# Batched sixteen-head cross-attention with residual addition and layer normalization

A Trainium2 kernel in raw Bass, and a series of changes to it. Each change is traced through the code, then its result is given.

A prologue transposes and splits the weights and the first batch into fp16 high and low halves. Each loop iteration then runs 32 steps for one batch, with four units of four heads, while tasks prepare the next batch and project the previous one. The tensor engine makes scores, transposes, projections and attention sums in PSUM; the scalar engine computes the exponentials and the high halves; the vector engine takes row maxima, saves tasks and normalizes; gpsimd sums probabilities and finishes the layer norm; sync issues the DMAs. In the loop, task results alternate between two PSUM banks of `ps_task`, and `v` has two buffers chosen by batch parity. Counting semaphores order everything: `task_ready` and `task_saved` count tasks made and saved, `top_ready` counts row maxima, and `y_ready` and `stored` order the output.

## The inputs

The reference program's inputs, by name, type and shape:

~~~text
x: float32 [8, 224, 512]
ctx_1024: float32 [8, 750, 512]
L0_xattn_Wq: float32 [512, 512]
L0_xattn_bq: float32 [512]
L0_xattn_Wk: float32 [512, 512]
L0_xattn_bk: float32 [512]
L0_xattn_Wv: float32 [512, 512]
L0_xattn_bv: float32 [512]
L0_xattn_Wo: float32 [512, 512]
L0_xattn_bo: float32 [512]
L0_xattn_gamma: float32 [512]
L0_xattn_beta: float32 [512]
~~~

## The kernel

This version passes the check below.

~~~python
from contextlib import ExitStack
import concourse.bass as bass
from concourse import mybir
F32 = mybir.dt.float32
F16 = mybir.dt.float16
ALU = mybir.AluOpType
ACT = mybir.ActivationFunctionType
AX = mybir.AxisListType
WSCALE = 16.0
DMA = 16
def build(nc, x, ctx_tokens, Wq, bq, Wk, bk, Wv, bv, Wo, bo, gamma, beta, out):
    B, NQ, D = x.shape
    NK = ctx_tokens.shape[1]
    HEADS = 16
    DK = D // HEADS
    P = 128
    DT = D // P
    QP = NQ // 2
    KT = 6
    KP = NK // KT
    KH = NK // 2
    HG = P // DK
    UNITS = HEADS // HG
    UNIT = 2 * HG
    STEPS = UNIT * UNITS
    LAST = B - 1
    SCORE_SCALE = 1.0 / (WSCALE * WSCALE * float(DK) ** 0.5)
    SPLIT_ROWS = ((0, 0), (1, 0), (0, 1))
    STACK_ROWS = DK * len(SPLIT_ROWS)
    STACK_DMAS = 4
    CTX_PARTS = (slice(0, 112), slice(112, KP))
    BANK_COLS = 512
    RING = 2
    PIECES = 3 * HG
    WARM_UP = 8
    MAX_SCALE = 1024.0
    NU = B * UNITS
    VECTOR_HEADS = (HG * (NU - 1) - 2, HG * (NU - 1) - 1)
    assert QP * 2 == NQ and KP * KT == NK and UNITS % 2 == 0 and STACK_ROWS + HG <= P and KT == 6
    VISIT = 1
    OWN = {0: ("K", 2, 1), 3: ("K", 3, 1), 4: ("Q", 2), 5: ("V", 3), 7: ("V", 4), 8: ("Q", 3), 11: ("V", 5)}
    NEXT = {2: ("ctxT", 0), 6: ("ctxT", 1), 10: ("ctxT", 2), 12: ("xT", 0), 13: ("K", 0, 0), 14: ("ctxT", 3), 15: ("V", 0),
            16: ("ctxT", 4), 19: ("K", 1, 0), 20: ("ctxT", 5), 22: ("V", 1), 23: ("xT", 1), 24: ("K", 0, 1), 26: ("Q", 0),
            27: ("V", 2), 28: ("Q", 1), 29: ("K", 1, 1), 30: ("K", 2, 0), 31: ("K", 3, 0)}
    OUTPUT = {18: ("O", 0), 21: ("O", 1)}
    TASK_BANKS = 2
    VISIT_BANK = VISIT % TASK_BANKS
    EARLY_V = [t[1] for t in NEXT.values() if t[0] == "V"]
    assert OWN.keys() | NEXT.keys() | OUTPUT.keys() == {s for s in range(STEPS) if s % UNIT != VISIT} and UNIT % TASK_BANKS == 0
    assert not OWN.keys() & NEXT.keys() and not (OWN.keys() | NEXT.keys()) & OUTPUT.keys()
    O_STEPS = sorted(OUTPUT)
    STAGES = {**{("attend", k): (2, VISIT) for k in range(KT)}, "sum_keys": (2, VISIT), "copy": (2, 2), ("invert", 0): (2, 3),
              ("invert", 1): (2, 4), "scale": (2, 5), "high": (2, 6), "low": (2, 7)}
    TAIL = {NU - 2: {**{("attend", k): max(k, 1) for k in range(KT)}, "sum_keys": 5, "copy": 6, ("invert", 0): 7, ("invert", 1): 8,
                     "scale": 9, "high": 10, "low": 10},
            NU - 1: {"copy": 11, ("invert", 0): 12, ("invert", 1): 13, "scale": 14, "high": 15, "low": 16}}
    HIGH_STEP, LOW_STEP = STAGES["high"][1], STAGES["low"][1]
    SUM_STEPS = ((1, 4, 0), (1, 5, 1), (1, 7, 2), (2, 0, 3))
    assert UNIT + LOW_STEP < O_STEPS[0] and O_STEPS[1] < 2 * UNIT + HIGH_STEP
    STEP_OF = {t: s for s, t in {**OWN, **NEXT, **OUTPUT}.items()}
    SPLIT_KINDS = ("ctxT", "xT", "K", "Q", "W")
    prologue = ([("xT", 0), ("xT", 1)] + [("ctxT", i) for i in range(3)] + [("W", "k", k) for k in range(DT)]
                + [("ctxT", i) for i in range(3, KT)] + [("K", 0, 0), ("W", "q", 0), ("W", "q", 1), ("K", 0, 1),
                   ("W", "q", 2), ("W", "q", 3), ("K", 1, 0), ("Q", 0), ("W", "v", 0), ("W", "v", 1), ("W", "v", 2), ("W", "v", 3),
                   ("K", 1, 1), ("W", "o", 0), ("W", "o", 1), ("W", "o", 2), ("W", "o", 3), ("Q", 1), ("K", 2, 0), ("V", 0), ("K", 3, 0), ("V", 1), ("V", 2)])
    PRO = len(prologue)
    PRO_BIASES = prologue.index(("K", 0, 0))
    def tasks_of(b):
        known = isinstance(b, int)
        found = dict(OWN) if not known or b < B else {}
        found.update(NEXT if not known or b < LAST else {})
        found.update(OUTPUT if not known or b > 0 else {})
        return found
    def is_last(u):
        return isinstance(u, int) and u == NU - 1
    def vector_sums(n):
        return isinstance(n, int) and n in VECTOR_HEADS
    def sums_on_gpsimd(n):
        return n - sum(i < n for i in VECTOR_HEADS) if isinstance(n, int) else n
    def has_next(b):
        return NEXT.items() <= tasks_of(b).items()
    def has_output(b):
        return OUTPUT.items() <= tasks_of(b).items()
    def iteration_tasks(b):
        found, splits = {}, 0
        for place, (s, t) in enumerate(sorted(tasks_of(b).items())):
            found[s] = (t, place, splits)
            splits += t[0] in SPLIT_KINDS
        return found
    def tasks_before(b):
        if isinstance(b, int):
            return PRO + sum(len(tasks_of(i)) for i in range(b))
        return PRO - len(OUTPUT) + (len(OWN) + len(NEXT) + len(OUTPUT)) * b
    def splits_before(b):
        return len([t for t in prologue if t[0] in SPLIT_KINDS]) + len([t for t in {**OWN, **NEXT}.values() if t[0] in SPLIT_KINDS]) * b
    def inputs_of(t):
        if t not in NEXT.values() or t[0] not in "KQV":
            return []
        if t[0] == "V":
            return [("ctxT", t[1])]
        return [("xT", 0), ("xT", 1)] if t[0] == "Q" else [("ctxT", i) for i in range(3 * t[2], 3 * t[2] + 3)]
    def batch_of(t, s, b):
        return b - 1 if s in OUTPUT else b + 1 if s in NEXT else b
    def saved_by(b, step):
        found = sorted(tasks_of(b))
        if step < 0:
            return -1 if step == -2 and not (isinstance(b, int) and b == 0) else 0
        return sum(s <= step for s in found)
    with ExitStack() as stack:
        def sb(name, shape, dt=F32):
            return stack.enter_context(nc.sbuf_tensor(name, shape, dt))
        def psum(name, shape):
            return stack.enter_context(nc.psum_tensor(name, shape, F32))
        def sem(name):
            return stack.enter_context(nc.semaphore(name))
        ps_scores = psum("ps_scores", [P, RING, 2 * BANK_COLS])
        ps_scoresT = psum("ps_scoresT", [P, 2, 512])
        ps_task = psum("ps_task", [P, TASK_BANKS, BANK_COLS])
        ps_attn = ps_task[:, VISIT_BANK]
        score_banks = [ps_scores[:, i, c:c + BANK_COLS] for i in range(RING) for c in (0, BANK_COLS)]
        pro_banks = score_banks + [ps_task[:, i] for i in range(TASK_BANKS)]
        PRO_BANKS = len(pro_banks)
        SUMS = 256
        wT = {w: sb(f"w{w}T", [P, 2, DT, D], F16) for w in "qkvo"}
        ctx_in = sb("ctx_in", [P, KT, D])
        x_in = sb("x_in", [P, 2, D])
        ctxT = sb("ctxT", [P, 2, DT, NK], F16)
        xT = sb("xT", [P, 2, DT, NQ], F16)
        KQ = NK + NQ
        Kc, Qc = slice(0, NK), slice(NK, KQ)
        parts = sb("parts", [P, UNITS, 2, KQ], F16)
        stacks = sb("stacks", [STACK_ROWS + HG, UNITS, HG, KQ], F16)
        v = [sb(f"v{p}", [P, KT, D]) for p in range(2)]
        probsT = sb("probsT", [P, 2, HG, KT, NQ])
        w_in = probsT[:].rearrange("p u h k q -> p (u h k q)")[:, 0:4 * DT * D].rearrange(
            "p (w t d) -> p w t d", w=4, t=DT)
        top = sb("top", [P, 2, HG + P])
        pair_sums = sb("pair_sums", [P, 3, NQ])
        head_sums = sb("head_sums", [P, 2, HG, NQ])
        ones = sb("ones", [P, DK])
        recip = sb("recip", [P, NQ])
        attn_sums = sb("attn_sums", [P, 2, NQ])
        attn = sb("attn", [P, NQ])
        attn_parts = sb("attn_parts", [P, 2, UNITS, NQ], F16)
        resid = sb("resid", [P, 2, D])
        y = sb("y", [P, 2, D])
        stats = sb("stats", [P, 2, 6])
        mean_var = sb("mean_var", [P, 2, 2])
        var_eps = sb("var_eps", [P, 2])
        rstd = sb("rstd", [P, 2])
        eps = sb("eps", [P, 1])
        minus_half = sb("minus_half", [P, 1])
        bias_rows = y[0:3 * DT, 0, 0:P]
        bias16 = {w: sb(f"b{w}16", [P, DT]) for w in "qkv"}
        rows = {n: sb(f"{n}_row", [P, D]) for n in ("gamma", "beta", "bo")}
        ident = sb("ident", [P, P])
        ctx_loaded, x_loaded = [sem(f"ctx_loaded{i}") for i in range(2)], sem("x_loaded")
        w_loaded = {w: sem(f"w{w}_loaded") for w in "qkvo"}
        bias_loaded, rows_loaded, bias_turned = sem("bias_loaded"), sem("rows_loaded"), sem("bias_turned")
        resid_loaded = sem("resid_loaded")
        stacked = [[sem(f"stacked{g}_{h}") for h in range(HG)] for g in range(UNITS)]
        stored = sem("stored")
        scores_ready, maxima_turned, scoresT_ready = sem("scores_ready"), sem("maxima_turned"), sem("scoresT_ready")
        task_ready, attn_ready, sums_ready = sem("task_ready"), sem("attn_ready"), sem("sums_ready")
        maxima_saved, probs_ready, attn_copied = sem("maxima_saved"), sem("probs_ready"), sem("attn_copied")
        high_saved, attn_high_saved = sem("high_saved"), sem("attn_high_saved")
        top_ready, task_saved = sem("top_ready"), sem("task_saved")
        top_zero = sem("top_zero")
        recip_ready, attn_scaled, attn_low_saved = sem("recip_ready"), sem("attn_scaled"), sem("attn_low_saved")
        last_sums_ready, last_scaled, last_ready = sem("last_sums_ready"), sem("last_scaled"), sem("last_ready")
        stats_ready, mean_ready, centered, bias_ready = sem("stats_ready"), sem("mean_ready"), sem("centered"), sem("bias_ready")
        ones_ready, ident_zero, ident_ready = sem("ones_ready"), sem("ident_zero"), sem("ident_ready")
        pick_zero, pick_ready = sem("pick_zero"), sem("pick_ready")
        pair_sums_ready, two_sums_ready, head_sums_ready = sem("pair_sums_ready"), sem("two_sums_ready"), sem("head_sums_ready")
        const_ready, resid_ready, var_eps_ready, rstd_ready = sem("const_ready"), sem("resid_ready"), sem("var_eps_ready"), sem("rstd_ready")
        y_scaled, y_ready = sem("y_scaled"), sem("y_ready")
        def need(eng, s, value):
            if not isinstance(value, int) or value > 0:
                eng.wait_ge(s, value)
        def dram(t, b):
            return t[b] if isinstance(b, int) else t[bass.ds(b, 1)].rearrange("a t d -> (a t) d")
        def batches(eng, iteration):
            iteration(0, 0)
            with eng.Fori(0, (LAST - 2) // 2) as pair:
                iteration(2 * pair + 1, 1)
                iteration(2 * pair + 2, 0)
            for b in (LAST - 2, LAST - 1, LAST, B):
                iteration(b, b % 2)
        def unit_before(b, g, back):
            u = UNITS * b + g - back
            return u if not isinstance(u, int) or 0 <= u < NU else None
        def due(stage, b, s):
            if isinstance(b, int) and b == B:
                return [(u, u % UNITS) for u in TAIL if TAIL[u].get(stage) == s]
            back, at = STAGES[stage]
            u = unit_before(b, s // UNIT, back)
            return [(u, (s // UNIT - back) % UNITS)] if s % UNIT == at and u is not None else []
        def head_and_tiles(u, piece):
            if is_last(u):
                return piece % HG, piece // HG
            return piece // 3, piece % 3
        def has_step(b, s):
            return not isinstance(b, int) or 0 <= STEPS * b + s < STEPS * B
        def task_bank(b, s):
            return ps_task[:, O_STEPS.index(s) if isinstance(b, int) and b == B else s % TASK_BANKS]
        def to_save(b, s):
            at, of = (s - 1, b) if s else (STEPS - 1, b - 1)
            if isinstance(of, int) and of < 0 or at not in tasks_of(of):
                return None
            t, place, splits = iteration_tasks(of)[at]
            return t, tasks_before(of) + place, splits_before(of) + splits, task_bank(of, at), batch_of(t, at, of), at in NEXT
        def visit_before(b, s):
            if isinstance(b, int) and b == B:
                return NU - 2
            at = s - TASK_BANKS
            tasks = tasks_of(b)
            while at >= 0 and at not in tasks and at % UNIT != VISIT:
                at -= TASK_BANKS
            return unit_before(b, at // UNIT, 2) if at >= 0 and at % UNIT == VISIT else None
        def pieces_of(s):
            i = s % UNIT
            return (2 * i - 4, 2 * i - 3) if i >= 2 else ()
        def split_views(t, bank, part):
            kind = t[0]
            if kind == "ctxT":
                i = t[1]
                return ctxT[:, part, :, KP * i:KP * i + KP], bank[:, 0:DT * KP].rearrange("p (k t) -> p k t", k=DT), None
            if kind == "xT":
                i = t[1]
                return xT[:, part, :, QP * i:QP * i + QP], bank[:, 0:DT * QP].rearrange("p (k t) -> p k t", k=DT), None
            if kind == "W":
                return wT[t[1]][:, part, t[2], :], bank[:, :], None
            g = t[1]
            if kind == "K":
                return parts[:, g, part, KH * t[2]:KH * t[2] + KH], bank[:, 0:KH], bias16["k"][:, g:g + 1]
            return parts[:, g, 1 - part, Qc], bank[:, 0:NQ], bias16["q"][:, g:g + 1]
        block = stack.enter_context(nc.Block())
        @block.sync
        def _(sp):
            def load_ctx(b, half):
                tokens = dram(ctx_tokens, b).rearrange("(k p) d -> p k d", p=KP)
                tiles = slice(KT // 2 * half, KT // 2 * half + KT // 2)
                for part in CTX_PARTS:
                    sp.dma_start(ctx_in[part, tiles], tokens[part, tiles]).then_inc(ctx_loaded[half], DMA)
            def load_x(b):
                sp.dma_start(x_in[0:QP], dram(x, b).rearrange("(q p) d -> p q d", p=QP)).then_inc(x_loaded, DMA)
            def load_resid(b):
                sp.dma_start(resid[0:QP], dram(x, b).rearrange("(q p) d -> p q d", p=QP)).then_inc(resid_loaded, DMA)
            def fill_stack(g):
                for h in range(HG):
                    rows_of_h = slice(DK * h, DK * h + DK)
                    for r, (q_part, k_part) in enumerate(SPLIT_ROWS):
                        to = slice(DK * r, DK * r + DK)
                        if q_part != k_part:
                            sp.dma_start(stacks[to, g, h, :], parts[rows_of_h, g, k_part, :]).then_inc(stacked[g][h], DMA)
                        else:
                            sp.dma_start(stacks[to, g, h, Kc], parts[rows_of_h, g, k_part, Kc]).then_inc(stacked[g][h], DMA)
                            sp.dma_start(stacks[to, g, h, Qc], parts[rows_of_h, g, 1 - q_part, Qc]).then_inc(stacked[g][h], DMA)
            def store(b, q):
                sp.dma_start(dram(out, b).rearrange("(q p) d -> p q d", p=QP)[:, q], y[0:QP, q]).then_inc(stored, DMA)
            def load_w(w, W):
                sp.dma_start(w_in[:, "qkvo".index(w)], W.rearrange("(t p) d -> p t d", p=P)).then_inc(w_loaded[w], DMA)
            load_x(0)
            load_ctx(0, 0)
            load_w("k", Wk)
            load_ctx(0, 1)
            for i, v in enumerate((bk, bq, bv)):
                sp.dma_start(bias_rows[DT * i:DT * i + DT], v.rearrange("(t p) -> t p", p=P)).then_inc(bias_loaded, DMA)
            load_w("q", Wq)
            load_w("v", Wv)
            load_w("o", Wo)
            sp.wait_ge(task_saved, prologue.index(("Q", 0)) + 1)
            fill_stack(0)
            for half in range(2):
                load_ctx(1, half)
            load_x(1)
            for name, v in (("gamma", gamma), ("beta", beta), ("bo", bo)):
                sp.dma_start(rows[name][0:QP], v.partition_broadcast(QP)).then_inc(rows_loaded, DMA)
            sp.wait_ge(task_saved, prologue.index(("Q", 1)) + 1)
            fill_stack(1)
            load_resid(0)
            def iteration(b, parity):
                tasks = iteration_tasks(b)
                before = tasks_before(b)
                def after(*kinds):
                    return before + max(tasks[STEP_OF[t]][1] for t in kinds) + 1
                def load_ctx_half(half):
                    sp.wait_ge(task_ready, after(*[("ctxT", KT // 2 * half + i) for i in range(KT // 2)]))
                    load_ctx(b + 2, half)
                def store_half(q):
                    if q == 1 and isinstance(b, int) and b == B:
                        sp.wait_ge(last_ready, 1)
                    else:
                        sp.wait_ge(y_ready, 2 * (b - 1) + q + 1)
                    store(b - 1, q)
                more_loads = has_next(b) and not (isinstance(b, int) and b == LAST - 1)
                if 0 in tasks:
                    for g in (2, 3):
                        sp.wait_ge(task_saved, after(("K", g, 1), ("Q", g)))
                        fill_stack(g)
                if more_loads:
                    for half in range(2):
                        load_ctx_half(half)
                    sp.wait_ge(task_ready, after(("xT", 0), ("xT", 1)))
                    load_x(b + 2)
                if has_output(b):
                    store_half(0)
                if has_next(b):
                    sp.wait_ge(task_saved, after(("K", 0, 0), ("K", 0, 1), ("Q", 0)))
                    fill_stack(0)
                if has_output(b):
                    store_half(1)
                if has_next(b):
                    sp.wait_ge(task_saved, after(("K", 1, 0), ("K", 1, 1), ("Q", 1)))
                    fill_stack(1)
                if has_output(b) and has_step(b, 0):
                    sp.wait_ge(stored, 2 * DMA * b)
                    load_resid(b)
            batches(sp, iteration)
            sp.wait_ge(stored, DMA * 2 * B)
        @block.tensor
        def _(pe):
            def project_output(q, bank, tiles, batch):
                for k in tiles:
                    if k == 0:
                        pe.wait_ge(attn_low_saved, UNITS * batch + UNITS - 1)
                    if k == UNITS - 1:
                        pe.wait_ge(attn_low_saved, UNITS * batch + UNITS)
                    for a, c in ((0, 0), (0, 1), (1, 0)):
                        last = nc.tensor.matmul(bank[0:QP, :], attn_parts[:, a, k, QP * q:QP * q + QP], wT["o"][:, c, k, :],
                                                start=(k == 0 and (a, c) == (0, 0)), stop=(k == UNITS - 1 and (a, c) == (1, 0)))
                return last
            def task(t, n, bank, batch):
                kind = t[0]
                if kind == "ctxT":
                    pe.wait_ge(ctx_loaded[t[1] // (KT // 2)], DMA * len(CTX_PARTS) * (batch + 1))
                    for k in range(DT):
                        last = nc.tensor.transpose(bank[:, KP * k:KP * k + KP], ctx_in[0:KP, t[1], P * k:P * k + P], ident[0:KP, 0:KP])
                elif kind == "xT":
                    pe.wait_ge(x_loaded, DMA * (batch + 1))
                    for k in range(DT):
                        last = nc.tensor.transpose(bank[:, QP * k:QP * k + QP], x_in[0:QP, t[1], P * k:P * k + P], ident[0:QP, 0:QP])
                elif kind == "W":
                    pe.wait_ge(w_loaded[t[1]], DMA)
                    for f in range(DT):
                        last = nc.tensor.transpose(bank[:, P * f:P * f + P], w_in[:, "qkvo".index(t[1]), f, P * t[2]:P * t[2] + P], ident[:])
                elif kind == "O":
                    last = project_output(t[1], bank, range(UNITS), batch)
                else:
                    first, n_mm = True, 3 * DT
                    for k in range(DT):
                        for a, c in ((0, 0), (0, 1), (1, 0)):
                            if kind == "K":
                                g, half = t[1], t[2]
                                dst, lhsT, rhs = bank[:, 0:KH], wT["k"][:, a, k, P * g:P * g + P], ctxT[:, c, k, KH * half:KH * half + KH]
                            elif kind == "Q":
                                g = t[1]
                                dst, lhsT, rhs = bank[:, 0:NQ], wT["q"][:, a, k, P * g:P * g + P], xT[:, c, k, :]
                            else:
                                i = t[1]
                                dst, lhsT, rhs = bank[0:KP, :], ctxT[:, a, k, KP * i:KP * i + KP], wT["v"][:, c, k, :]
                            n_mm -= 1
                            last = nc.tensor.matmul(dst, lhsT, rhs, start=first, stop=(n_mm == 0))
                            first = False
                last.then_inc(task_ready, 1)
            def scores(s, batch):
                g, h, q = s // UNIT, s % UNIT // 2, s % 2
                if q == 0:
                    pe.wait_ge(stacked[g][h], DMA * STACK_DMAS * (batch + 1))
                need(pe, top_ready, STEPS * batch + s - RING + 1)
                for keys in (slice(0, BANK_COLS), slice(BANK_COLS, NK)):
                    last = nc.tensor.matmul(ps_scores[0:QP, s % RING, keys], stacks[0:STACK_ROWS, g, h, NK + QP * q:NK + QP * q + QP],
                                            stacks[0:STACK_ROWS, g, h, keys], start=True, stop=True)
                last.then_inc(scores_ready, 1)
            def turn_maxima(u, g):
                pe.wait_ge(top_ready, UNIT * (u + 1))
                need(pe, probs_ready, PIECES * u - 1)
                for q in range(2):
                    last = nc.tensor.transpose(ps_scoresT[:, 0, QP * q:QP * q + QP], top[0:QP, g % 2, HG * q:HG * q + P],
                                               ident[0:QP, 0:QP])
                last.then_inc(maxima_turned, 1)
            def scores_keymajor(u, g, piece):
                h, j = head_and_tiles(u, piece)
                if piece == 0:
                    pe.wait_ge(maxima_saved, u + 1)
                elif piece == 1:
                    need(pe, probs_ready, PIECES * u)
                else:
                    pe.wait_ge(probs_ready, PIECES * u + piece - 1)
                for i in range(2):
                    k = 2 * j + i
                    last = nc.tensor.matmul(ps_scoresT[0:KP, piece % 2, NQ * i:NQ * i + NQ],
                                            stacks[:, g, h, KP * k:KP * k + KP], stacks[:, g, h, Qc],
                                            start=True, stop=True)
                last.then_inc(scoresT_ready, 1)
            def attend(u, g, k, batch, of_batch):
                if k == 0:
                    pe.wait_ge(probs_ready, PIECES * (u + 1))
                if g == 0 and k not in EARLY_V:
                    place = next(place for t, place, _ in iteration_tasks(batch).values() if t == ("V", k))
                    pe.wait_ge(task_saved, tasks_before(batch) + place + 1)
                for h in range(HG):
                    c = DK * h
                    last = nc.tensor.matmul(ps_attn[c:c + DK, 0:NQ], v[of_batch][0:KP, k, P * g + c:P * g + c + DK],
                                            probsT[0:KP, g % 2, h, k, :], start=(k == 0), stop=(k == KT - 1),
                                            tile_position=(0, c))
                last.then_inc(attn_ready, 1)
            def attend_last(k):
                u, g = NU - 1, UNITS - 1
                pe.wait_ge(probs_ready, PIECES * u + HG * (k // 2 + 1))
                for bank, signal in ((0, attn_ready), (1, sums_ready)):
                    for h in range(HG):
                        c = DK * h
                        last = nc.tensor.matmul(ps_scores[c:c + DK, 0, BANK_COLS * bank:BANK_COLS * bank + NQ],
                                                v[LAST % 2][0:KP, k, P * g + c:P * g + c + DK] if bank == 0 else ones[0:KP, :],
                                                probsT[0:KP, g % 2, h, k, :], start=(k == 0), stop=(k == KT - 1),
                                                tile_position=(0, c))
                    if bank == 0 or k == KT - 1:
                        last.then_inc(signal, 1)
            def sum_keys(u, g):
                pe.wait_ge(head_sums_ready, sums_on_gpsimd(HG * (u + 1)))
                if isinstance(u, int):
                    need(pe, last_sums_ready, sum(n < HG * (u + 1) for n in VECTOR_HEADS))
                for h in range(HG):
                    c = DK * h
                    last = nc.tensor.matmul(ps_attn[c:c + DK, SUMS:SUMS + NQ], ones[0:KP, :], head_sums[0:KP, g % 2, h, :],
                                            start=True, stop=True, tile_position=(0, c))
                last.then_inc(sums_ready, 1)
            pe.wait_ge(ident_ready, 1)
            for _ in range(WARM_UP):
                nc.tensor.matmul(ps_scoresT[:, 0, 0:P], ident[:], ident[:], start=True, stop=True)
            for n, t in enumerate(prologue):
                if n >= PRO_BANKS:
                    pe.wait_ge(task_saved, n - PRO_BANKS + 1)
                if n == PRO_BIASES:
                    pe.wait_ge(bias_loaded, 3 * DMA)
                    nc.tensor.transpose(ps_scoresT[:, 0, 0:3 * DT], bias_rows[:], ident[0:3 * DT, 0:3 * DT]).then_inc(bias_turned, 1)
                if t[0] in "KQ":
                    own = [("xT", 1)] if t[0] == "Q" else [("ctxT", 3 * t[2] + 2)]
                    pe.wait_ge(task_saved, max(prologue.index(i) for i in own + [("W", t[0].lower(), DT - 1)]) + 1)
                task(t, n, pro_banks[n % PRO_BANKS], 0)
            pe.wait_ge(task_saved, max(n for n in range(PRO) if n % PRO_BANKS < len(score_banks)) + 1)
            pe.wait_ge(pick_ready, 1)
            pe.wait_ge(ones_ready, 1)
            scores(0, 0)
            def iteration(b, parity):
                tasks = iteration_tasks(b)
                before = tasks_before(b)
                for s in range(STEPS):
                    g = s // UNIT
                    if has_step(b, s + 1):
                        scores((s + 1) % STEPS, b if s < STEPS - 1 else b + 1)
                    u = unit_before(b, g, 1)
                    if u is not None:
                        if s % UNIT == 0:
                            turn_maxima(u, (g - 1) % UNITS)
                        for piece in pieces_of(s):
                            scores_keymajor(u, (g - 1) % UNITS, piece)
                    if due(("attend", 0), b, s) and not (isinstance(b, int) and b == B):
                        pe.wait_ge(task_saved, before + saved_by(b, s - TASK_BANKS))
                    for k in range(KT):
                        for u, g_u in due(("attend", k), b, s):
                            attend(u, g_u, k, b if g >= 2 else b - 1, parity if g >= 2 else 1 - parity)
                    for u, g_u in due("sum_keys", b, s):
                        sum_keys(u, g_u)
                    if isinstance(b, int) and b == B:
                        for k in range(KT):
                            if s == 4 + k:
                                attend_last(k)
                    if s in tasks:
                        t, place, _ = tasks[s]
                        pe.wait_ge(task_saved, before + max([saved_by(b, s - TASK_BANKS)] + [tasks[STEP_OF[i]][1] + 1 for i in inputs_of(t)]))
                        visited = visit_before(b, s)
                        if visited is not None:
                            pe.wait_ge(attn_copied, visited + 1)
                        if isinstance(b, int) and b == B:
                            project_output(t[1], task_bank(b, s), [UNITS - 1], b - 1).then_inc(task_ready, 1)
                        else:
                            task(t, before + place, task_bank(b, s), batch_of(t, s, b))
                    if isinstance(b, int) and b == B and s == 2 * UNIT - 1:
                        pe.wait_ge(task_saved, before)
                        pe.wait_ge(attn_copied, NU - 1)
                        for at, (t, _, _) in tasks.items():
                            project_output(t[1], task_bank(b, at), range(UNITS - 1), b - 1)
            batches(pe, iteration)
        @block.scalar
        def _(act):
            def high_part(t, n, bank):
                if t[0] not in SPLIT_KINDS:
                    return
                act.wait_ge(task_ready, n + 1)
                dst, src, b16 = split_views(t, bank, 0)
                if b16 is not None:
                    nc.scalar.activation(dst, src, ACT.Identity, bias=b16).then_inc(high_saved, 1)
                else:
                    nc.scalar.activation(dst, src, ACT.Copy, scale=WSCALE if t[0] == "W" else 1.0).then_inc(high_saved, 1)
            def save_maxima(u, g):
                act.wait_ge(maxima_turned, u + 1)
                nc.scalar.activation(stacks[STACK_ROWS:STACK_ROWS + HG, g, :, Qc],
                                     ps_scoresT[0:HG, 0:1, 0:NQ].broadcast_to([HG, HG, NQ]),
                                     ACT.Copy, scale=1.0 / MAX_SCALE).then_inc(maxima_saved, 1)
            def exp(u, g, piece):
                h, j = head_and_tiles(u, piece)
                act.wait_ge(scoresT_ready, PIECES * u + piece + 1)
                if piece == 0:
                    need(act, attn_ready, KT * (u - 1))
                    need(act, pair_sums_ready, HG * (u - 1))
                nc.scalar.activation(probsT[0:KP, g % 2, h, 2 * j:2 * j + 2, :].rearrange("p k q -> p (k q)"),
                                     ps_scoresT[0:KP, piece % 2, 0:2 * NQ], ACT.Exp, scale=SCORE_SCALE).then_inc(probs_ready, 1)
            def copy_attn(u):
                act.wait_ge(sums_ready, u + 1)
                need(act, attn_scaled, u)
                source = (ps_attn if not is_last(u) else ps_scores[:, 0]).rearrange("p (a q) -> p a q", a=2)
                nc.scalar.copy(attn_sums[:], source[:, :, 0:NQ]).then_inc(attn_copied, 1)
            def attn_high(u, g, task_n):
                act.wait_ge(attn_scaled, u + 1)
                if task_n is not None:
                    act.wait_ge(task_ready, task_n)
                nc.scalar.activation(attn_parts[:, 0, g, :], attn[:], ACT.Identity,
                                     bias=bias16["v"][:, g:g + 1]).then_inc(attn_high_saved, 1)
            for n, t in enumerate(prologue):
                if n == PRO_BIASES:
                    act.wait_ge(bias_ready, 3)
                high_part(t, n, pro_banks[n % PRO_BANKS])
            def iteration(b, parity):
                tasks = iteration_tasks(b)
                before = tasks_before(b)
                for s in range(STEPS):
                    g = s // UNIT
                    saved = to_save(b, s)
                    if saved is not None:
                        t, n, _, bank, _, _ = saved
                        high_part(t, n, bank)
                    for u, _ in due("copy", b, s):
                        copy_attn(u)
                    u = unit_before(b, g, 1)
                    if u is not None:
                        if s % UNIT == 0:
                            save_maxima(u, (g - 1) % UNITS)
                        for piece in pieces_of(s):
                            exp(u, (g - 1) % UNITS, piece)
                    for u, g_u in due("high", b, s):
                        after_o = before + tasks[O_STEPS[1]][1] + 1 if g_u == 0 and has_output(b) else None
                        attn_high(u, g_u, after_o)
            batches(act, iteration)
        @block.vector
        def _(dve):
            def save_task(t, n, splits, bank, batch, parity):
                kind = t[0]
                if kind in SPLIT_KINDS:
                    dst, src, b16 = split_views(t, bank, 1)
                    high = split_views(t, bank, 0)[0]
                    dve.wait_ge(high_saved, splits + 1)
                    if kind == "W":
                        nc.vector.scalar_tensor_tensor(dst, src, WSCALE, high, ALU.mult, ALU.subtract).then_inc(task_saved, 1)
                    elif b16 is not None:
                        nc.vector.scalar_tensor_tensor(dst, src, b16, high, ALU.add, ALU.subtract).then_inc(task_saved, 1)
                    else:
                        nc.vector.tensor_tensor(dst, src, high, ALU.subtract).then_inc(task_saved, 1)
                elif kind == "V":
                    dve.wait_ge(task_ready, n + 1)
                    nc.vector.tensor_copy(v[parity][0:KP, t[1]], bank[0:KP, :]).then_inc(task_saved, 1)
                else:
                    q = t[1]
                    dve.wait_ge(task_ready, n + 1)
                    if q == 0:
                        dve.wait_ge(resid_ready, 2 * (batch + 1))
                    nc.vector.scalar_tensor_tensor(y[0:QP, q], bank[0:QP, :], 1.0 / (WSCALE * WSCALE), resid[0:QP, q],
                                                   ALU.mult, ALU.add).then_inc(task_saved, 1)
                    dve.wait_ge(task_saved, n + 1)
                    nc.vector.bn_stats(stats[0:QP, q], y[0:QP, q]).then_inc(stats_ready, 1)
            def mean_of(q):
                nc.vector.bn_aggr(mean_var[0:QP, q], stats[0:QP, q]).then_inc(mean_ready, 1)
            def center(q, batch):
                dve.wait_ge(rstd_ready, 2 * batch + q + 1)
                nc.vector.tensor_scalar(y[0:QP, q], y[0:QP, q], mean_var[0:QP, q, 0:1], rstd[0:QP, q:q + 1],
                                        ALU.subtract, ALU.mult).then_inc(centered, 1)
            def gamma_beta(q, batch):
                dve.wait_ge(centered, 2 * batch + q + 1)
                nc.vector.tensor_tensor(y[0:QP, q], y[0:QP, q], rows["gamma"][0:QP], ALU.mult).then_inc(last_scaled, 1)
                dve.wait_ge(last_scaled, 1)
                nc.vector.tensor_tensor(y[0:QP, q], y[0:QP, q], rows["beta"][0:QP], ALU.add).then_inc(last_ready, 1)
            def row_max(s, T, unit):
                g, h, q = s // UNIT, s % UNIT // 2, s % 2
                if s % UNIT == 0:
                    need(dve, maxima_turned, unit - 1)
                dve.wait_ge(scores_ready, T + 1)
                nc.vector.tensor_reduce(top[0:QP, g % 2, HG * q + h:HG * q + h + 1], ps_scores[0:QP, s % RING, 0:NK],
                                        AX.X, ALU.max).then_inc(top_ready, 1)
            def invert_sums(u, half):
                cols = slice(QP * half, QP * half + QP)
                dve.wait_ge(attn_copied, u + 1)
                nc.vector.reciprocal(recip[:, cols], attn_sums[:, 1, cols]).then_inc(recip_ready, 1)
            def scale_attn(u):
                need(dve, attn_high_saved, u)
                need(dve, attn_low_saved, u)
                dve.wait_ge(recip_ready, 2 * (u + 1))
                nc.vector.tensor_tensor(attn[:], attn_sums[:, 0], recip[:], ALU.mult).then_inc(attn_scaled, 1)
            def sum_head(u, g, h):
                dve.wait_ge(probs_ready, PIECES * u + 3 * h + 3)
                nc.vector.tensor_reduce(head_sums[0:KP, g % 2, h, :], probsT[0:KP, g % 2, h].rearrange("p k q -> p q k"),
                                        AX.X, ALU.add).then_inc(last_sums_ready, 1)
            def attn_low(u, g):
                dve.wait_ge(attn_high_saved, u + 1)
                nc.vector.scalar_tensor_tensor(attn_parts[:, 1, g, :], attn[:], bias16["v"][:, g:g + 1],
                                               attn_parts[:, 0, g, :], ALU.add, ALU.subtract).then_inc(attn_low_saved, 1)
            nc.vector.memset(top[:], 0.0).then_inc(top_zero, 1)
            splits = 0
            for n, t in enumerate(prologue):
                if n == PRO_BIASES:
                    dve.wait_ge(bias_turned, 1)
                    for i, w in enumerate("kqv"):
                        nc.vector.tensor_scalar(bias16[w][:], ps_scoresT[:, 0, DT * i:DT * i + DT], WSCALE, None,
                                                ALU.mult).then_inc(bias_ready, 1)
                    dve.wait_ge(bias_ready, 3)
                save_task(t, n, splits, pro_banks[n % PRO_BANKS], 0, 0)
                splits += t[0] in SPLIT_KINDS
            dve.wait_ge(top_zero, 1)
            row_max(0, 0, 0)
            def iteration(b, parity):
                tasks = iteration_tasks(b)
                before = tasks_before(b)
                for s in range(STEPS):
                    T = STEPS * b + s
                    g = s // UNIT
                    if has_output(b) and s - 2 in O_STEPS:
                        dve.wait_ge(stats_ready, 2 * (b - 1) + O_STEPS.index(s - 2) + 1)
                    if has_step(b, s + 1):
                        row_max((s + 1) % STEPS, T + 1, UNITS * b + (s + 1) // UNIT)
                    if has_output(b) and s - 2 in O_STEPS:
                        mean_of(O_STEPS.index(s - 2))
                    saved = to_save(b, s)
                    if saved is not None:
                        t, n, splits, bank, batch, of_next = saved
                        save_task(t, n, splits, bank, batch, 1 - parity if of_next and s else parity)
                    for back, i, h in SUM_STEPS:
                        u = unit_before(b, g, back)
                        if u is not None and s % UNIT == i and vector_sums(HG * u + h):
                            sum_head(u, (g - back) % UNITS, h)
                    for half in range(2):
                        for u, _ in due(("invert", half), b, s):
                            invert_sums(u, half)
                    for u, _ in due("scale", b, s):
                        scale_attn(u)
                    for u, g_u in due("low", b, s):
                        attn_low(u, g_u)
                    last = isinstance(b, int) and b == B
                    wait_for_rstd = 4 if last else 3
                    if has_output(b) and s - wait_for_rstd in O_STEPS:
                        center(O_STEPS.index(s - wait_for_rstd), b - 1)
                        if last and s - wait_for_rstd == O_STEPS[1]:
                            dve.wait_ge(rows_loaded, 3 * DMA)
                            gamma_beta(1, b - 1)
            batches(dve, iteration)
        @block.gpsimd
        def _(pool):
            nc.gpsimd.memset(ident[:], 0.0).then_inc(ident_zero, 1)
            pool.wait_ge(ident_zero, 1)
            nc.gpsimd.affine_select(out=ident[:], in_=ident[:], compare_op=ALU.not_equal, fill=1.0, base=0,
                                    pattern=[[-1, P]], channel_multiplier=1).then_inc(ident_ready, 1)
            nc.gpsimd.memset(ones[:], 1.0).then_inc(ones_ready, 1)
            nc.gpsimd.memset(eps[:], 1e-5).then_inc(const_ready, 1)
            nc.gpsimd.memset(minus_half[:], -0.5).then_inc(const_ready, 1)
            pool.wait_ge(const_ready, 2)
            nc.gpsimd.memset(stacks[STACK_ROWS:STACK_ROWS + HG, :, :, Kc], 0.0).then_inc(pick_zero, 1)
            pool.wait_ge(pick_zero, 1)
            for g in range(UNITS):
                k_rows = stacks[STACK_ROWS:STACK_ROWS + HG, g, :, Kc]
                last = nc.gpsimd.affine_select(out=k_rows, in_=k_rows, compare_op=ALU.not_equal, fill=-MAX_SCALE,
                                               base=0, pattern=[[-1, HG], [0, NK]], channel_multiplier=1)
            last.then_inc(pick_ready, 1)
            pool.wait_ge(pick_ready, 1)
            def sum_head(u, g, h):
                n = sums_on_gpsimd(HG * u + h)
                pool.wait_ge(probs_ready, PIECES * u + 3 * h + 3)
                need(pool, head_sums_ready, n)
                nc.gpsimd.tensor_tensor(pair_sums[0:KP], probsT[0:KP, g % 2, h, 0:3, :], probsT[0:KP, g % 2, h, 3:6, :],
                                        ALU.add).then_inc(pair_sums_ready, 1)
                if h == 0:
                    need(pool, sums_ready, u - 1)
                pool.wait_ge(pair_sums_ready, n + 1)
                nc.gpsimd.tensor_tensor(head_sums[0:KP, g % 2, h, :], pair_sums[0:KP, 0], pair_sums[0:KP, 1],
                                        ALU.add).then_inc(two_sums_ready, 1)
                pool.wait_ge(two_sums_ready, n + 1)
                nc.gpsimd.tensor_tensor(head_sums[0:KP, g % 2, h, :], head_sums[0:KP, g % 2, h, :], pair_sums[0:KP, 2],
                                        ALU.add).then_inc(head_sums_ready, 1)
            def add_bo(q, batch):
                if q == 0:
                    pool.wait_ge(resid_loaded, DMA * (batch + 1))
                nc.gpsimd.tensor_tensor(resid[0:QP, q], resid[0:QP, q], rows["bo"][0:QP], ALU.add).then_inc(resid_ready, 1)
            def rstd_of(q, batch):
                pool.wait_ge(mean_ready, 2 * batch + q + 1)
                nc.gpsimd.tensor_tensor(var_eps[0:QP, q:q + 1], mean_var[0:QP, q, 1:2], eps[0:QP], ALU.add).then_inc(var_eps_ready, 1)
                pool.wait_ge(var_eps_ready, 2 * batch + q + 1)
                nc.gpsimd.tensor_tensor(rstd[0:QP, q:q + 1], var_eps[0:QP, q:q + 1], minus_half[0:QP], ALU.pow).then_inc(rstd_ready, 1)
            def times_gamma(q, batch):
                pool.wait_ge(centered, 2 * batch + q + 1)
                nc.gpsimd.tensor_tensor(y[0:QP, q], y[0:QP, q], rows["gamma"][0:QP], ALU.mult).then_inc(y_scaled, 1)
            def plus_beta(q, batch):
                pool.wait_ge(y_scaled, 2 * batch + q + 1)
                nc.gpsimd.tensor_tensor(y[0:QP, q], y[0:QP, q], rows["beta"][0:QP], ALU.add).then_inc(y_ready, 1)
            pool.wait_ge(rows_loaded, 3 * DMA)
            def iteration(b, parity):
                for s in range(STEPS):
                    g = s // UNIT
                    for back, i, h in SUM_STEPS:
                        u = unit_before(b, g, back)
                        if u is not None and s % UNIT == i and not vector_sums(HG * u + h) and not is_last(u):
                            sum_head(u, (g - back) % UNITS, h)
                    if has_output(b):
                        for q in range(2):
                            if s == 9 + q:
                                add_bo(q, b - 1)
                            if s == O_STEPS[q] + 2:
                                rstd_of(q, b - 1)
                        for q in range(1 if isinstance(b, int) and b == B else 2):
                            if s == O_STEPS[q] + 4:
                                times_gamma(q, b - 1)
                            if s == O_STEPS[q] + 5:
                                plus_beta(q, b - 1)
            batches(pool, iteration)
_INS = ["x", "ctx_1024", "L0_xattn_Wq", "L0_xattn_bq", "L0_xattn_Wk", "L0_xattn_bk", "L0_xattn_Wv", "L0_xattn_bv",
        "L0_xattn_Wo", "L0_xattn_bo", "L0_xattn_gamma", "L0_xattn_beta"]
def kernel(**inputs):
    import numpy as np
    import concourse.bacc as bacc
    from concourse.bass_utils import run_bass_kernel_spmd
    nc = bacc.Bacc("TRN2", target_bir_lowering=False, num_devices=1)
    arrays, args = {}, []
    for name in _INS:
        a = np.ascontiguousarray(inputs[name])
        arrays[f"in_{name}"] = a
        args.append(nc.dram_tensor(f"in_{name}", a.shape, mybir.dt.from_np(a.dtype), kind="ExternalInput").ap())
    result = nc.dram_tensor("out_y", inputs["x"].shape, F32, kind="ExternalOutput").ap()
    build(nc, *args, result)
    r = run_bass_kernel_spmd(nc, [arrays], core_ids=[0])
    return r.results[0]["out_y"]
~~~

## The check

Each version is built for the chip and then run in the instruction-level simulator with its race detector on. The run must end, and the outputs must be finite and agree with the reference within bounds. A version can fail by a data race (a PSUM bank conflict among them), a semaphore race, a deadlock, NaN or inf, wrong values, a read of memory that it has not written, or a refusal by the build. The simulator fills memory that was never written with NaN and refuses most reads of bytes that still belong to an earlier tile.

## Change 1, to the kernel above

~~~diff
--- before.py
+++ after.py
@@ -55,6 +55,7 @@
                      "scale": 9, "high": 10, "low": 10},
             NU - 1: {"copy": 11, ("invert", 0): 12, ("invert", 1): 13, "scale": 14, "high": 15, "low": 16}}
     HIGH_STEP, LOW_STEP = STAGES["high"][1], STAGES["low"][1]
+    LN_STEP = 3 * UNIT
     SUM_STEPS = ((1, 4, 0), (1, 5, 1), (1, 7, 2), (2, 0, 3))
     assert UNIT + LOW_STEP < O_STEPS[0] and O_STEPS[1] < 2 * UNIT + HIGH_STEP
     STEP_OF = {t: s for s, t in {**OWN, **NEXT, **OUTPUT}.items()}
@@ -625,14 +626,17 @@
                     g = s // UNIT
                     if has_output(b) and s - 2 in O_STEPS:
                         dve.wait_ge(stats_ready, 2 * (b - 1) + O_STEPS.index(s - 2) + 1)
+                    saved = to_save(b, s)
+                    if saved is not None and saved[0][0] == "V":
+                        t, n, splits, bank, batch, of_next = saved
+                        save_task(t, n, splits, bank, batch, 1 - parity if of_next and s else parity)
                     if has_step(b, s + 1):
                         row_max((s + 1) % STEPS, T + 1, UNITS * b + (s + 1) // UNIT)
                     if has_output(b) and s - 2 in O_STEPS:
                         mean_of(O_STEPS.index(s - 2))
-                    saved = to_save(b, s)
-                    if saved is not None:
+                    if saved is not None and saved[0][0] != "V":
                         t, n, splits, bank, batch, of_next = saved
-                        save_task(t, n, splits, bank, batch, 1 - parity if of_next and s else parity)
+                        save_task(t, n, splits, bank, batch, parity)
                     for back, i, h in SUM_STEPS:
                         u = unit_before(b, g, back)
                         if u is not None and s % UNIT == i and vector_sums(HG * u + h):
~~~

The change defines LN_STEP and makes the vector engine save V tasks ahead of row_max in each step, leaving the saves of all other kinds after mean_of. Two things are to be checked: whether the task_ready wait for a V task can always be met without the top_ready increment of the row_max now behind it, and whether every V save still writes the v buffer of its own batch.

At vector step s, with `T = STEPS * b + s`, the row maxima 0 to T are already issued, so `top_ready` reaches T + 1 without the `row_max` of this step. The V task being saved is the tensor engine's task of step s - 1. Ahead of it on that queue the newest `scores` is for T, and `STEPS * batch + s - RING + 1` with RING = 2 asks for T - 1. `turn_maxima` asks for at most T - 1. The task's own `task_saved` wait reaches back to step s - 3, saved in vector step s - 2. The `task_ready` wait can therefore be met.

V tasks of steps 5, 7 and 11 have `of_next` False and go to `v[parity]`. Those of steps 15, 22 and 27 are saved at steps 16, 23 and 28, where s is nonzero, and go to `v[1 - parity]`, the next batch's buffer. That buffer was last read by `attend` at step 9, before step 15 on the tensor queue, so `task_ready` orders the overwrite. Other kinds ignore `parity`, and the two tests are opposite, so each task is saved once.

Verdict: it passes the check.

Result: the version passed the check.

## Change 2, to the kernel above

~~~diff
--- before.py
+++ after.py
@@ -55,9 +55,11 @@
                      "scale": 9, "high": 10, "low": 10},
             NU - 1: {"copy": 11, ("invert", 0): 12, ("invert", 1): 13, "scale": 14, "high": 15, "low": 16}}
     HIGH_STEP, LOW_STEP = STAGES["high"][1], STAGES["low"][1]
+    LN_STEP = 3 * UNIT
     SUM_STEPS = ((1, 4, 0), (1, 5, 1), (1, 7, 2), (2, 0, 3))
     assert UNIT + LOW_STEP < O_STEPS[0] and O_STEPS[1] < 2 * UNIT + HIGH_STEP
     STEP_OF = {t: s for s, t in {**OWN, **NEXT, **OUTPUT}.items()}
+    V_A_BATCH = sum(t[0] == "V" for t in (*OWN.values(), *NEXT.values()))
     SPLIT_KINDS = ("ctxT", "xT", "K", "Q", "W")
     prologue = ([("xT", 0), ("xT", 1)] + [("ctxT", i) for i in range(3)] + [("W", "k", k) for k in range(DT)]
                 + [("ctxT", i) for i in range(3, KT)] + [("K", 0, 0), ("W", "q", 0), ("W", "q", 1), ("K", 0, 1),
@@ -163,7 +165,7 @@
         scores_ready, maxima_turned, scoresT_ready = sem("scores_ready"), sem("maxima_turned"), sem("scoresT_ready")
         task_ready, attn_ready, sums_ready = sem("task_ready"), sem("attn_ready"), sem("sums_ready")
         maxima_saved, probs_ready, attn_copied = sem("maxima_saved"), sem("probs_ready"), sem("attn_copied")
-        high_saved, attn_high_saved = sem("high_saved"), sem("attn_high_saved")
+        high_saved, attn_high_saved, v_saved = sem("high_saved"), sem("attn_high_saved"), sem("v_saved")
         top_ready, task_saved = sem("top_ready"), sem("task_saved")
         top_zero = sem("top_zero")
         recip_ready, attn_scaled, attn_low_saved = sem("recip_ready"), sem("attn_scaled"), sem("attn_low_saved")
@@ -485,10 +487,13 @@
             batches(pe, iteration)
         @block.scalar
         def _(act):
-            def high_part(t, n, bank):
-                if t[0] not in SPLIT_KINDS:
+            def high_part(t, n, bank, parity=0, copy_v=False):
+                if t[0] == "O" or t[0] == "V" and not copy_v:
                     return
                 act.wait_ge(task_ready, n + 1)
+                if t[0] == "V":
+                    nc.scalar.copy(v[parity][0:KP, t[1]], bank[0:KP, :]).then_inc(v_saved, 1)
+                    return
                 dst, src, b16 = split_views(t, bank, 0)
                 if b16 is not None:
                     nc.scalar.activation(dst, src, ACT.Identity, bias=b16).then_inc(high_saved, 1)
@@ -529,8 +534,8 @@
                     g = s // UNIT
                     saved = to_save(b, s)
                     if saved is not None:
-                        t, n, _, bank, _, _ = saved
-                        high_part(t, n, bank)
+                        t, n, _, bank, _, of_next = saved
+                        high_part(t, n, bank, 1 - parity if of_next and s else parity, True)
                     for u, _ in due("copy", b, s):
                         copy_attn(u)
                     u = unit_before(b, g, 1)
@@ -545,7 +550,7 @@
             batches(act, iteration)
         @block.vector
         def _(dve):
-            def save_task(t, n, splits, bank, batch, parity):
+            def save_task(t, n, splits, bank, batch, parity, v_copied=None):
                 kind = t[0]
                 if kind in SPLIT_KINDS:
                     dst, src, b16 = split_views(t, bank, 1)
@@ -557,6 +562,9 @@
                         nc.vector.scalar_tensor_tensor(dst, src, b16, high, ALU.add, ALU.subtract).then_inc(task_saved, 1)
                     else:
                         nc.vector.tensor_tensor(dst, src, high, ALU.subtract).then_inc(task_saved, 1)
+                elif v_copied is not None:
+                    dve.wait_ge(v_saved, v_copied)
+                    dve.sem_inc(task_saved, 1)
                 elif kind == "V":
                     dve.wait_ge(task_ready, n + 1)
                     nc.vector.tensor_copy(v[parity][0:KP, t[1]], bank[0:KP, :]).then_inc(task_saved, 1)
@@ -617,6 +625,9 @@
                 splits += t[0] in SPLIT_KINDS
             dve.wait_ge(top_zero, 1)
             row_max(0, 0, 0)
+            def v_copies(b, s):
+                done = sum(t[0] == "V" for at, t in tasks_of(b).items() if at < s)
+                return V_A_BATCH * b + done
             def iteration(b, parity):
                 tasks = iteration_tasks(b)
                 before = tasks_before(b)
@@ -625,14 +636,15 @@
                     g = s // UNIT
                     if has_output(b) and s - 2 in O_STEPS:
                         dve.wait_ge(stats_ready, 2 * (b - 1) + O_STEPS.index(s - 2) + 1)
+                    saved = to_save(b, s)
                     if has_step(b, s + 1):
                         row_max((s + 1) % STEPS, T + 1, UNITS * b + (s + 1) // UNIT)
                     if has_output(b) and s - 2 in O_STEPS:
                         mean_of(O_STEPS.index(s - 2))
-                    saved = to_save(b, s)
                     if saved is not None:
                         t, n, splits, bank, batch, of_next = saved
-                        save_task(t, n, splits, bank, batch, 1 - parity if of_next and s else parity)
+                        v_copied = None if t[0] != "V" else v_copies(b, s)
+                        save_task(t, n, splits, bank, batch, parity, v_copied)
                     for back, i, h in SUM_STEPS:
                         u = unit_before(b, g, back)
                         if u is not None and s % UNIT == i and vector_sums(HG * u + h):
@@ -713,10 +725,12 @@
                                 add_bo(q, b - 1)
                             if s == O_STEPS[q] + 2:
                                 rstd_of(q, b - 1)
-                        for q in range(1 if isinstance(b, int) and b == B else 2):
-                            if s == O_STEPS[q] + 4:
+                        last = isinstance(b, int) and b == B
+                        for q in range(1 if last else 2):
+                            at = O_STEPS[q] + 4 if last else LN_STEP + 2 * q
+                            if s == at:
                                 times_gamma(q, b - 1)
-                            if s == O_STEPS[q] + 5:
+                            if s == at + 1:
                                 plus_beta(q, b - 1)
             batches(pool, iteration)
 _INS = ["x", "ctx_1024", "L0_xattn_Wq", "L0_xattn_bq", "L0_xattn_Wk", "L0_xattn_bk", "L0_xattn_Wv", "L0_xattn_bv",
~~~

The change has the scalar engine copy V tasks after the prologue, the vector engine raise task_saved for them with sem_inc after waiting on v_saved, and gpsimd run times_gamma and plus_beta from LN_STEP. Two things are to be checked: whether y_ready still orders each store after plus_beta, and whether every earlier save counted in task_saved has finished when sem_inc raises it.

`plus_beta` follows `times_gamma` by one step, at steps 25 and 27 of 32, and waits for `y_scaled`. It raises `y_ready` to `2 * (b - 1) + q + 1`, the value `store_half` waits for. The last iteration keeps steps 22 and 23. Each store that waits on `y_ready` still follows its `plus_beta`.

In iteration 0 `before` is 35. `("Q", 2)` at step 4 has place 3, so its save takes `task_saved` from 38 to 39. Sync waits for 39 before `fill_stack(2)`, which reads `parts[rows_of_h, g, k_part, :]`, including the low Q half that this save writes. At vector step 6 `("V", 3)` waits `v_saved` >= 1 and issues `dve.sem_inc(task_saved, 1)`. The scalar copy behind `v_saved` rests on a tensor task that waited only for 35 + `saved_by(0, 3)` = 38, which leaves Q 2 out.

The Trainium skill's PSUM page says semaphore operations run on the sequencer, which waits for earlier instructions to be dispatched, not completed. The `sem_inc` can thus supply 39 while the Q 2 save is in flight, and sync's wait can pass on either increment.

Verdict: it fails with a semaphore race.

Result: the version failed with a semaphore race.

~~~text
SemaphoreRace: DVE (I-7252) increments semaphore 141:task_saved from 39 to 40 and is not ordered after SP (I-108)'s wait for it >= 39, which can be met by DVE (I-7248) (incremented it to 39) and also by this update: on hardware the wait may pass after either.
~~~

## Change 3, to the kernel above

~~~diff
--- before.py
+++ after.py
@@ -469,7 +469,7 @@
                                 attend_last(k)
                     if s in tasks:
                         t, place, _ = tasks[s]
-                        pe.wait_ge(task_saved, before + max([saved_by(b, s - TASK_BANKS)] + [tasks[STEP_OF[i]][1] + 1 for i in inputs_of(t)]))
+                        pe.wait_ge(task_saved, max([saved_by(b, s - TASK_BANKS)] + [before + tasks[STEP_OF[i]][1] + 1 for i in inputs_of(t)]))
                         visited = visit_before(b, s)
                         if visited is not None:
                             pe.wait_ge(attn_copied, visited + 1)
@@ -527,10 +527,9 @@
                 before = tasks_before(b)
                 for s in range(STEPS):
                     g = s // UNIT
-                    saved = to_save(b, s)
-                    if saved is not None:
-                        t, n, _, bank, _, _ = saved
-                        high_part(t, n, bank)
+                    if s - 1 in tasks:
+                        t, place, _ = tasks[s - 1]
+                        high_part(t, before + place, task_bank(b, s - 1))
                     for u, _ in due("copy", b, s):
                         copy_attn(u)
                     u = unit_before(b, g, 1)
@@ -629,10 +628,10 @@
                         row_max((s + 1) % STEPS, T + 1, UNITS * b + (s + 1) // UNIT)
                     if has_output(b) and s - 2 in O_STEPS:
                         mean_of(O_STEPS.index(s - 2))
-                    saved = to_save(b, s)
-                    if saved is not None:
-                        t, n, splits, bank, batch, of_next = saved
-                        save_task(t, n, splits, bank, batch, 1 - parity if of_next and s else parity)
+                    if s - 1 in tasks:
+                        t, place, splits = tasks[s - 1]
+                        save_task(t, before + place, splits_before(b) + splits, task_bank(b, s - 1), batch_of(t, s - 1, b),
+                                  1 - parity if s - 1 in NEXT else parity)
                     for back, i, h in SUM_STEPS:
                         u = unit_before(b, g, back)
                         if u is not None and s % UNIT == i and vector_sums(HG * u + h):
~~~

The change moves before inside the max of the tensor engine's task_saved wait and has scalar and vector pick a step's save from the current iteration's tasks at s - 1 instead of to_save. Two things are to be checked: whether the task_saved wait covers the previous use of the task's bank in every iteration, and whether the task of step STEPS - 1 is saved.

`before` is 35 in iteration 0, and a runtime expression where `batches` calls `iteration(2 * pair + 1, 1)` inside `eng.Fori`. `saved_by` always returns a Python int. In iteration 0, step 2 reuses bank 0 after the task of step 0, which is the 36th save. The wait is now `saved_by(0, 0)` = 1, already met by the prologue's 35 saves, so the bank's earlier use is not covered. That fault acts only when the kernel runs.

The build stops sooner. Where `inputs_of(t)` is empty, `max` has a single item and compares nothing. At step 13 `("K", 0, 0)` has three `ctxT` inputs, so in the loop `max` must order the int 10 against `before + 2`, whose value exists only at run time. Python needs a truth value for that comparison while the tensor body is traced, and there is none.

The task of step 31, `("K", 3, 0)`, would also stay unsaved, because at s = 0 the test is whether -1 is in `tasks`. Those lines sit in the scalar and vector bodies, traced after the tensor body, so the build is refused first.

Verdict: the build refuses it.

Result: the version was refused by the build.

~~~text
ValueError: Cannot take boolean of RuntimeValue at compile time! Try & or | instead
  line 321, in build: @block.tensor
  line 485, in _: batches(pe, iteration)
  line 185, in batches: iteration(2 * pair + 1, 1)
  line 472, in iteration: pe.wait_ge(task_saved, max([saved_by(b, s - TASK_BANKS)] + [before + tasks[STEP_OF[i]][1] + 1 for i in inputs_of(t)]))
~~~

## Change 4, on top of change 1

~~~diff
--- before.py
+++ after.py
@@ -634,9 +634,10 @@
                         row_max((s + 1) % STEPS, T + 1, UNITS * b + (s + 1) // UNIT)
                     if has_output(b) and s - 2 in O_STEPS:
                         mean_of(O_STEPS.index(s - 2))
-                    if saved is not None and saved[0][0] != "V":
+                    saved = to_save(b, s)
+                    if saved is not None:
                         t, n, splits, bank, batch, of_next = saved
-                        save_task(t, n, splits, bank, batch, parity)
+                        save_task(t, n, splits, bank, batch, 1 - parity if of_next and s else parity)
                     for back, i, h in SUM_STEPS:
                         u = unit_before(b, g, back)
                         if u is not None and s % UNIT == i and vector_sums(HG * u + h):
@@ -717,10 +718,12 @@
                                 add_bo(q, b - 1)
                             if s == O_STEPS[q] + 2:
                                 rstd_of(q, b - 1)
-                        for q in range(1 if isinstance(b, int) and b == B else 2):
-                            if s == O_STEPS[q] + 4:
+                        last = isinstance(b, int) and b == B
+                        for q in range(1 if last else 2):
+                            at = O_STEPS[q] + 4 if last else LN_STEP + 2 * q
+                            if s == at:
                                 times_gamma(q, b - 1)
-                            if s == O_STEPS[q] + 5:
+                            if s == at + 1:
                                 plus_beta(q, b - 1)
             batches(pool, iteration)
 _INS = ["x", "ctx_1024", "L0_xattn_Wq", "L0_xattn_bq", "L0_xattn_Wk", "L0_xattn_bk", "L0_xattn_Wv", "L0_xattn_bv",
~~~

The change calls to_save again after mean_of and runs save_task there for any kind, keeping the V branch ahead of row_max, and moves times_gamma and plus_beta to steps from LN_STEP except in the last iteration. Two things are to be checked: whether each task raises task_saved exactly once, and whether y is finished and stored before the next batch's save overwrites it.

In iteration 0 `("V", 3)` runs at tensor step 5, with 39 tasks ahead of it. At vector step 6 the branch ahead of `row_max` calls `save_task`, which copies bank 1 into `v[0][0:KP, 3]` and raises `task_saved` to 40. After `mean_of`, `to_save` returns the same tuple, and `if saved is not None:` calls `save_task` again for the same tile. Its only wait is `task_ready` >= 40, already met before the first copy, and the `row_max` between them waits on `scores_ready`. No wait covers the first copy's completion, so two writes of one tile are unordered, and the task counts twice.

A second fault harms the data. The first increment satisfies `("V", 4)` at tensor step 7, which waits for 35 + 5 = 40 and writes the same bank while the second copy may be reading it. The unordered writes exist as soon as the second copy is issued, and the `row_max` ahead of it needs the tensor engine only through the `scores` of its step 6, before the task of step 7.

For `y`, `plus_beta` at steps 25 and 27 raises `y_ready`, and `stored`, `resid_loaded` and `resid_ready` hold back the next batch's save. That place holds, but the double write is a data race.

Verdict: it fails with a data race.

Result: the version failed with a data race.

~~~text
RaceCondition: Single-core race (core 0)
WRITE(v0) without proper synchronization with prior op WRITE(v0) which is DVE instruction #51, but this WRITE is only synchronized with DVE instructions through #48.
Prior Instruction I-7160 : DVE TensorCopy wait:S[task_ready]>=40 out=[dt.float32@v0_set+1536:[[3072, 125], [1, 512]]] in=[dt.float32@ps_task_set+512:[[1024, 125], [1, 512]]]  update:S[task_saved]++1
Current Instruction I-7164 : DVE TensorCopy wait:S[task_ready]>=40 out=[dt.float32@v0_set+1536:[[3072, 125], [1, 512]]] in=[dt.float32@ps_task_set+512:[[1024, 125], [1, 512]]]  update:S[task_saved]++1
Prior Instruction Traceback:
  File
~~~
